# A change to a kernel

A Trainium2 kernel in Tile. Each change is traced through the code before it is run; then its result is given, and at the end why.

## The inputs

From the reference program:

~~~python
kernel_name = 'mk_conv_preact_d2_conv_nhwc32_825e79'
~~~

The reference program's inputs, by name, type and shape:

~~~text
x: float32 [16, 256, 32, 32]
L0_conv_pos_embedding: float32 [1, 1024, 256]
L0_conv_w_qkv: float32 [256, 384]
L0_conv_w_out: float32 [128, 256]
L0_conv_b_out: float32 [256]
L0_conv_w_ff1: float32 [256, 128]
L0_conv_b_ff1: float32 [128]
L0_conv_w_ff2: float32 [128, 256]
L0_conv_b_ff2: float32 [256]
L0_conv_g1: float32 [256]
L0_conv_beta1: float32 [256]
L0_conv_g2: float32 [256]
L0_conv_beta2: float32 [256]
L1_conv_rel_h: float32 [1, 256, 1, 32]
L1_conv_rel_w: float32 [1, 256, 32, 1]
L1_conv_gate_w: float32 [256, 256, 3]
L1_conv_gate_b: float32 [256]
L1_conv_in_proj_w: float32 [1024, 256]
L1_conv_conv_w: float32 [512, 1, 4]
L1_conv_conv_b: float32 [512]
L1_conv_x_proj_w: float32 [144, 512]
L1_conv_dt_proj_w: float32 [512, 16]
L1_conv_dt_proj_b: float32 [512]
L1_conv_A_log: float32 [512, 64]
L1_conv_D: float32 [512]
L1_conv_out_proj_w: float32 [256, 512]
~~~

## The kernel

This version passes the check below.

~~~python
from contextlib import ExitStack
from itertools import chain
import concourse.bass as bass
import concourse.tile as tile
from concourse import mybir
from concourse._compat import with_exitstack
from concourse.bass import ds, ts
from concourse.masks import make_identity
F32 = mybir.dt.float32
BF16 = mybir.dt.bfloat16
AF = mybir.ActivationFunctionType
ALU = mybir.AluOpType
AX = mybir.AxisListType
PSUM = bass.MemoryType.PSUM
DRAM = bass.MemoryType.DRAM
P = 128
C = 256
KC = C // P
L = 1024
HL = 512
NG = 16
HEADS, DH = 4, 32
INNER = HEADS * DH
NJ = L // P
DI = 512
ND = DI // P
NS = 64
RANK = 16
CONV = 4
TB = 512
NT = L // TB
SLOTS = 16
UNITS = ND * NT * 4 * 8
_COLS = {}
_n = 0
for _name, _w in (
    ("b_out", KC), ("b_ff2", KC), ("g1", KC), ("beta1", KC), ("g2", KC), ("beta2", KC),
    ("b_ff1", 1), ("conv_b", ND), ("dt_b", ND), ("D", ND),
    ("conv_w", ND * CONV), ("rel_h", KC * 32), ("rel_w", KC * 32), ("A_log", ND * NS),
):
    _COLS[_name] = (_n, _w)
    _n += _w
NV = _n
@with_exitstack
def attention_then_scan_kernel(
    ctx: ExitStack,
    tc: tile.TileContext,
    x: bass.AP,
    pos: bass.AP,
    w_qk: bass.AP,
    w_v: bass.AP,
    w_out: bass.AP,
    w_ff1: bass.AP,
    w_ff2: bass.AP,
    w_gate: bass.AP,
    w_in: bass.AP,
    w_x: bass.AP,
    w_dt: bass.AP,
    w_o: bass.AP,
    gate_bias: bass.AP,
    vecs: bass.AP,
    out: bass.AP,
):
    nc = tc.nc
    B = x.shape[0]
    def pool(name, bufs, **kw):
        return ctx.enter_context(tc.tile_pool(name=name, bufs=bufs, **kw))
    const = pool("const", 1)
    wts = pool("wts", 1)
    wide = pool("wide", 9)
    half = pool("half", 4)
    ptp = pool("ptp", 4)
    small = pool("small", 2)
    dutp = pool("dutp", 6)
    blk = pool("blk", 2)
    hst = pool("hst", 1)
    dram = pool("dram", 2, space=DRAM)
    dram1 = pool("dram1", 1, space=DRAM)
    aps = pool("aps", 4, space=PSUM)
    yps = pool("yps", 1, space=PSUM)
    accp = pool("accp", 1, space=PSUM)
    mm = pool("mm", 2, space=PSUM)
    def psum(name, dims=P):
        return mm.tile([P, HL], F32, name=name, tag="mm")[:dims]
    def work(name, n=L):
        return wide.tile([P, L + 2 + CONV], F32, name=name, tag="wide")[:, :n]
    def hwork(name):
        return half.tile([P, HL], F32, name=name, tag="half")
    def hs(h):
        return ts(h, HL)
    vec = const.tile([P, NV], F32, name="vec")
    nc.sync.dma_start(vec, vecs)
    def col(name, i=0, n=1):
        o, w = _COLS[name]
        assert i + n <= w
        return vec[:, o + i : o + i + n]
    gate_b = const.tile([1, C], F32, name="gate_b")
    nc.sync.dma_start(gate_b, gate_bias)
    one_row = const.tile([1, P], F32, name="one_row")
    nc.vector.memset(one_row, 1.0)
    ident = const.tile([P, P], F32, name="ident")
    make_identity(nc, ident)
    avg = const.tile([P, P], F32, name="avg")
    nc.vector.memset(avg, 1.0 / C)
    eps = const.tile([P, 1], F32, name="eps")
    nc.vector.memset(eps, 1e-5)
    cwh = const.tile([P, ND * CONV], F32, name="cwh")
    nc.vector.tensor_scalar(cwh, col("conv_w", 0, ND * CONV), 0.5, None, ALU.mult)
    cbh = const.tile([P, ND], F32, name="cbh")
    nc.vector.tensor_scalar(cbh, col("conv_b", 0, ND), 0.5, None, ALU.mult)
    a_neg = work("a_neg", ND * NS)
    nc.scalar.activation(a_neg, col("A_log", 0, ND * NS), AF.Exp)
    nc.vector.tensor_scalar(a_neg, a_neg, -1.0, None, ALU.mult)
    acol = const.tile([P, DI // 2], F32, name="acol")
    a2 = work("a2", 2 * P).rearrange("p (j n i) -> p j n i", j=2, i=2)
    for k in range(ND):
        ps = psum("acol_ps")[:, :64].rearrange("p (q s) -> p q s", q=4)
        nc.vector.memset(a2, 0.0)
        for j in range(2):
            nc.vector.tensor_copy(a2[:, j, :, j], a_neg[:, ts(k, NS)])
        for j in range(2):
            nc.tensor.matmul(
                ps, a2[:, j].rearrange("p n i -> p (n i)"),
                ident.rearrange("p (q j s) -> p q j s", q=4, j=2)[:, :, j],
                start=(j == 0), stop=(j == 1),
            )
        nc.scalar.copy(acol[:, ts(k, 64)].rearrange("p (q s) -> p q s", q=4), ps)
    pick = const.tile([P, 8, NS, 2], BF16, name="pick")
    for e in range(2):
        some = ident[ds(64 * e, 48), ds(64 * e, 48)].rearrange("p (r j i) -> p r i j", r=3, j=2)
        one = work("one", 16).rearrange("p (i j) -> p i j", j=2)[ds(64 * e, 48)]
        nc.vector.tensor_tensor(one, some[:, 0], some[:, 1], ALU.add)
        nc.vector.tensor_tensor(one, one, some[:, 2], ALU.add)
        nc.vector.tensor_copy(
            pick[ds(64 * e, 48)], one.unsqueeze(2).to_broadcast([48, 8, NS, 2])
        )
    par = const.tile([P, 2], F32, name="par")
    for j in range(2):
        nc.vector.tensor_reduce(par[:, j : j + 1], ident[:, j:P:2], AX.X, ALU.add)
    turn = const.tile([P, 4, 2, 64], F32, name="turn")
    nc.vector.memset(turn, 0.0)
    grid = ident.rearrange("p (m r) -> p m r", r=8)
    for e in range(4):
        for j in range(2):
            v = turn[:, e, j].rearrange("p (m e) -> p m e", e=4)[:, :, e]
            nc.vector.tensor_copy(v, grid[:, :, 2 * e + j])
    dsel = const.tile([P, ND, 2, 32], F32, name="dsel")
    nc.vector.memset(dsel, 0.0)
    one = work("one", 32).rearrange("p (j s) -> p j s", j=2)
    nc.vector.tensor_reduce(
        one, ident.rearrange("p (q j s) -> p j s q", q=4, j=2), AX.X, ALU.add
    )
    for k in range(ND):
        nc.vector.tensor_scalar(dsel[:, k, :, :16], one, col("D", k), None, ALU.mult)
    ones = dram1.tile([1, L], F32, name="ones", tag="ones")
    t = work("ones_s")[:1]
    nc.vector.memset(t, 1.0)
    nc.sync.dma_start(ones, t)
    rel = dram1.tile([C, L], F32, name="rel", tag="rel")
    for k in range(KC):
        t = work("rel_s").rearrange("p (i j) -> p i j", j=32)
        rh = col("rel_h", 32 * k, 32).unsqueeze(1).to_broadcast([P, 32, 32])
        rw = col("rel_w", 32 * k, 32).unsqueeze(2).to_broadcast([P, 32, 32])
        nc.vector.tensor_copy(t, rh)
        nc.vector.tensor_tensor(t, t, rw, ALU.add)
        nc.sync.dma_start(rel[ts(k, P), :], t)
    def weights(*specs):
        w = wts.tile([P, 4672], F32, name="w", tag="w")
        at, views = 0, []
        for src, k in specs:
            n = src.shape[-1]
            if k == 0:
                v = w[: src.shape[0], at : at + n]
                nc.sync.dma_start(v, src)
                at += n
            else:
                v = w[:, at : at + k * n].rearrange("p (k e) -> p k e", k=k)
                nc.sync.dma_start(v, src.rearrange("(k p) e -> p k e", p=P))
                at += k * n
            views.append(v)
        return views
    def grouped(ap):
        return ap.rearrange("p (h g t) -> p h g t", g=NG, t=2)
    def over_group(s):
        return s.unsqueeze(1).unsqueeze(3).to_broadcast([P, L // (2 * NG), NG, 2])
    def group_norm(src, dst):
        def sum_of(part, s, k):
            view = part.rearrange("p (h g t) -> p g h t", g=NG, t=2)
            nc.vector.tensor_reduce(s[:, k, :], view, AX.XY, ALU.add)
        def mean_of(s, name):
            m = psum(f"{name}_ps")[:, :NG]
            for k in range(KC):
                nc.tensor.matmul(m, avg, s[:, k, :], start=(k == 0), stop=(k == KC - 1))
            return m
        per = C / (C * L / NG)
        s = small.tile([P, KC, NG], F32, name="gn_s", tag="gn_s")
        sum_of(src[0], s, 0)
        yield 1.2
        sum_of(src[1], s, 1)
        m = mean_of(s, "gn_m")
        yield 1.2
        s = small.tile([P, KC, NG], F32, name="gn_q", tag="gn_s")
        qs = []
        nc.vector.tensor_scalar(m, m, per, None, ALU.mult)
        for k in range(KC):
            nc.vector.tensor_tensor(grouped(dst[k]), grouped(src[k]), over_group(m), ALU.subtract)
            q = work("gn_sq")
            nc.scalar.activation(q, dst[k], AF.Square)
            qs.append(q)
            yield 1.2
        sum_of(qs[0], s, 0)
        yield 1.2
        sum_of(qs[1], s, 1)
        del qs, q
        v = mean_of(s, "gn_v")
        yield 1.2
        nc.scalar.activation(v, v, AF.Ln, bias=eps, scale=per)
        nc.scalar.activation(v, v, AF.Exp, scale=-0.5)
        yield 1.5
        for k in range(KC):
            nc.vector.tensor_tensor(grouped(dst[k]), grouped(dst[k]), over_group(v), ALU.mult)
            yield 1.2
    def layer_norm(src, dst, g, b):
        def mean_of(parts, name):
            m = psum(name)
            for k in range(KC):
                nc.tensor.matmul(m, avg, parts[k], start=(k == 0), stop=(k == KC - 1))
            return m
        def centre(h, m):
            qs = []
            for k in range(KC):
                d = dst[k][:, hs(h)]
                nc.vector.tensor_tensor(d, src[k][:, hs(h)], m, ALU.subtract)
                q = hwork("ln_sq")
                nc.scalar.activation(q, d, AF.Square)
                qs.append(q)
            return qs
        m = mean_of([t[:, hs(0)] for t in src], "ln_m")
        yield 1
        q0 = centre(0, m)
        m = mean_of([t[:, hs(1)] for t in src], "ln_m")
        yield 1.2
        q1 = centre(1, m)
        vs = [mean_of(q0, "ln_v")]
        yield 1.2
        vs.append(mean_of(q1, "ln_v"))
        yield 1
        for v in vs:
            nc.scalar.activation(v, v, AF.Ln, bias=eps)
        for v in vs:
            nc.scalar.activation(v, v, AF.Exp, scale=-0.5)
        yield 2
        for h in range(2):
            for k in range(KC):
                d = dst[k][:, hs(h)]
                nc.vector.tensor_tensor(d, d, vs[h], ALU.mult)
                nc.scalar.activation(d, d, AF.Identity, bias=col(b, k), scale=col(g, k))
            yield 1.2
    state = [dict() for _ in range(B)]
    def load_x(b, src):
        xs = []
        for k in range(KC):
            t = work("xs")
            nc.sync.dma_start(t, src[ts(k, P), :])
            xs.append(t)
        return xs
    def store(dst, tiles):
        for k, t in enumerate(tiles):
            nc.sync.dma_start(dst[ts(k, P), :], t)
    def attention_layer(b):
        wqk_s, wv_s, wout_s, wff1_s, wff2_s = weights(
            (w_qk, KC), (w_v, KC), (w_out, 1), (w_ff1, KC), (w_ff2, 1)
        )
        xs = load_x(b, x[b])
        tok = load_x(b, pos)
        yield 1
        gn = [work("gn") for _ in range(KC)]
        yield from group_norm(xs, gn)
        for k in range(KC):
            nc.vector.tensor_tensor(tok[k], tok[k], gn[k], ALU.add)
            yield 1.4
        kept = dram.tile([C, L], F32, name="kept", tag="kept")
        store(kept, tok)
        xn = [work("xn") for _ in range(KC)]
        yield from layer_norm(tok, xn, "g1", "beta1")
        vv = []
        for g in range(2):
            t = work("vv").rearrange("p (j h e) -> p j h e", j=NJ // 2, h=HEADS)
            nc.vector.memset(t[:, :, :, DH:], 1.0)
            ps = psum("v_ps").rearrange("p (j e) -> p j e", j=NJ // 2)
            for j in range(NJ // 2):
                for k in range(KC):
                    nc.tensor.matmul(
                        ps[:, j, :], xn[k][:, ts(g * (NJ // 2) + j, P)], wv_s[:, k, :],
                        start=(k == 0), stop=(k == KC - 1),
                    )
            nc.scalar.copy(t[:, :, :, :DH], ps.rearrange("p j (h d) -> p j h d", h=HEADS))
            vv.append(t)
            yield 1
        def query_key(pair):
            qa, ka = work("qa"), work("ka")
            for e in range(2):
                nc.sync.dma_start(ka[2 * DH * e + DH : 2 * DH * e + DH + 1], ones)
            for hf in range(2):
                ps = psum("qk_ps")
                for k in range(KC):
                    nc.tensor.matmul(
                        ps, wqk_s[:, k, ts(pair, P)], xn[k][:, hs(hf)],
                        start=(k == 0), stop=(k == KC - 1),
                    )
                for e in range(2):
                    o = 2 * DH * e
                    nc.scalar.activation(
                        qa[o : o + DH, hs(hf)], ps[o : o + DH], AF.Copy, scale=DH**-0.5
                    )
                    nc.scalar.copy(ka[o : o + DH, hs(hf)], ps[o + DH : o + 2 * DH])
                    yield 1
            return qa, ka
        ao = sums = None
        av = None
        def evacuate(pair, hf, e):
            h, o = 2 * pair + e, 2 * DH * e
            nc.scalar.copy(ao[ts(h, DH), hs(hf)], av[o : o + DH])
            nc.scalar.copy(sums[ts(h, DH), hs(hf)], av[o + DH : o + 2 * DH])
        for pair in range(HEADS // 2):
            qa, ka = yield from query_key(pair)
            mx = small.tile([P, 2, NJ, 2], F32, name="mx", tag="mx")
            waiting = []
            def maxima():
                for s, e, c, hf in waiting:
                    nc.vector.tensor_reduce(mx[:, e, c, hf : hf + 1], s, AX.X, ALU.max)
                waiting.clear()
            for c in range(NJ):
                for hf in range(2):
                    maxima()
                    for e in range(2):
                        r = ds(2 * DH * e, DH)
                        s = psum("s_ps")
                        nc.tensor.matmul(s, qa[r, ts(c, P)], ka[r, hs(hf)], start=True, stop=True)
                        waiting.append((s, e, c, hf))
                    yield 1.2
            maxima()
            neg = small.tile([P, 2, NJ], F32, name="neg", tag="neg")
            nc.vector.tensor_reduce(neg, mx, AX.X, ALU.max, negate=True)
            for e in range(2):
                o = 2 * DH * e + DH
                for hf in range(2):
                    row = psum("row_ps", 1)
                    for c in range(NJ // 2):
                        i = hf * (NJ // 2) + c
                        nc.tensor.matmul(
                            row[:, ts(c, P)], neg[:, e, i : i + 1], ident, start=True, stop=True
                        )
                    nc.scalar.copy(qa[o : o + 1, hs(hf)], row)
                yield 1.2
            if pair == 0:
                ao, sums = work("ao"), work("sums")
            for hf in range(2):
                pts = []
                def values(j):
                    for e in range(2):
                        nc.tensor.matmul(
                            av[ts(e, 2 * DH)],
                            vv[j // (NJ // 2)][:, j % (NJ // 2), 2 * pair + e, :], pts[e],
                            start=(j == 0), stop=(j == NJ - 1),
                        )
                    pts.clear()
                for j in range(NJ):
                    if j == 1:
                        av = accp.tile([P, HL], F32, name="av", tag="av")
                    if pts:
                        values(j - 1)
                    for e in range(2):
                        r = ds(2 * DH * e, DH + 1)
                        s = psum("st_ps")
                        nc.tensor.matmul(s, ka[r, ts(j, P)], qa[r, hs(hf)], start=True, stop=True)
                        pt = ptp.tile([P, HL], F32, name="pt", tag="pt")
                        nc.scalar.activation(pt, s, AF.Exp)
                        pts.append(pt)
                    if j == 0 and hf == 1:
                        evacuate(pair, 0, 1)
                    yield 1.2
                values(NJ - 1)
                evacuate(pair, hf, 0)
                yield 1
            evacuate(pair, 1, 1)
            yield 1
        den = dram.tile([2, HEADS, L], F32, name="den", tag="den")
        nc.sync.dma_start(den[0], sums[::DH, :])
        few = small.tile([P, HEADS * L // P], F32, name="few", tag="few")
        rows = [den[i].rearrange("h (p c) -> (h p) c", c=HEADS * L // P) for i in range(2)]
        nc.sync.dma_start(few, rows[0])
        tok = load_x(b, kept)
        yield 1
        yield 1
        nc.vector.reciprocal(few, few)
        yield 0.5
        nc.sync.dma_start(rows[1], few)
        for h in range(HEADS):
            nc.sync.dma_start(sums[ts(h, DH)], den[1, h : h + 1].partition_broadcast(DH))
        yield 1
        yield 1
        yield 1
        outs = []
        for hf in range(2):
            nc.vector.tensor_tensor(ao[:, hs(hf)], ao[:, hs(hf)], sums[:, hs(hf)], ALU.mult)
            for k in range(KC):
                for i, ps in outs:
                    if i == k:
                        t = tok[k][:, hs(0)]
                        nc.vector.scalar_tensor_tensor(t, ps, col("b_out", k), t, ALU.add, ALU.add)
            outs.clear()
            for k in range(KC):
                ps = psum("o_ps")
                nc.tensor.matmul(ps, wout_s[:, 0, ts(k, P)], ao[:, hs(hf)], start=True, stop=True)
                outs.append((k, ps))
            yield 1.5
        for k, ps in outs:
            t = tok[k][:, hs(1)]
            nc.vector.scalar_tensor_tensor(t, ps, col("b_out", k), t, ALU.add, ALU.add)
        del outs, ps
        yield 1.2
        xs = load_x(b, x[b])
        xn = [work("xn2") for _ in range(KC)]
        yield from layer_norm(tok, xn, "g2", "beta2")
        hdn = work("hdn")
        f1 = []
        for hf in range(2):
            nc.vector.tensor_tensor(xs[hf], xs[hf], tok[hf], ALU.add)
            ps = psum("f1_ps")
            for k in range(KC):
                nc.tensor.matmul(
                    ps, wff1_s[:, k, :], xn[k][:, hs(hf)], start=(k == 0), stop=(k == KC - 1)
                )
            f1.append(ps)
            yield 1.5
        for hf in range(2):
            nc.scalar.activation(hdn[:, hs(hf)], f1[hf], AF.Gelu, bias=col("b_ff1"))
        yield 2
        outs = []
        for hf in range(3):
            for k, ps in enumerate(outs):
                t = xs[k][:, hs(hf - 1)]
                nc.vector.scalar_tensor_tensor(t, ps, col("b_ff2", k), t, ALU.add, ALU.add)
            outs = []
            for k in range(KC if hf < 2 else 0):
                ps = psum("f2_ps")
                nc.tensor.matmul(ps, wff2_s[:, 0, ts(k, P)], hdn[:, hs(hf)], start=True, stop=True)
                outs.append(ps)
            yield 1.2
        state[b]["xs"] = xs
        xr = dram.tile([C, L], F32, name="xr", tag="xr")
        state[b]["xr"] = xr
        store(xr, xs)
    def scan_inputs(b):
        st = state[b]
        wx_s, win_s, wdt_s, wg_s = weights(
            (w_x, ND), (w_in, KC), (w_dt, 0), (w_gate.rearrange("c t o -> c (t o)"), KC)
        )
        wg_s = wg_s.rearrange("p k (t o) -> p k t o", t=3)
        xs = st.pop("xs")
        xp = [work("xp", L + 2) for _ in range(KC)]
        body = [t[:, 1 : L + 1] for t in xp]
        for t in xp:
            nc.vector.memset(t[:, 0:1], 0.0)
            nc.vector.memset(t[:, L + 1 : L + 2], 0.0)
        yield from group_norm(xs, body)
        del xs
        rels = load_x(b, rel)
        yield 1
        for k in range(KC):
            nc.vector.tensor_tensor(body[k], body[k], rels[k], ALU.add)
            yield 1.4
        del rels
        zs = dram.tile([DI, L], F32, name="zs", tag="zs")
        ready = []
        def finish_z():
            for d, hf, z, t, ps in ready:
                nc.vector.scalar_tensor_tensor(z[:, hs(hf)], t, 1.0, ps, ALU.add, ALU.mult)
                if hf == 1:
                    nc.sync.dma_start(zs[ts(d, P), :], z)
            ready.clear()
        for d in range(ND):
            z = work("z")
            for hf in range(2):
                finish_z()
                ps = psum("z_ps")
                for k in range(KC):
                    nc.tensor.matmul(
                        ps, win_s[:, k, ds(DI + d * P, P)], body[k][:, hs(hf)],
                        start=(k == 0), stop=(k == KC - 1),
                    )
                t = hwork("z_t")
                nc.scalar.activation(t, ps, AF.Tanh, scale=0.5)
                ready.append((d, hf, z, t, ps))
                yield 1
        del z, t, ps
        us, ups = [], []
        ud = dram.tile([DI, L], F32, name="ud", tag="ud")
        gs = dram.tile([C, L], F32, name="gs", tag="gs")
        def project(d, hf):
            if hf == 0:
                ups.append(work("up", L + CONV - 1))
                nc.vector.memset(ups[d][:, : CONV - 1], 0.0)
                us.append(work("u"))
            ps = psum("u_ps")
            for k in range(KC):
                nc.tensor.matmul(
                    ps, win_s[:, k, ts(d, P)], body[k][:, hs(hf)],
                    start=(k == 0), stop=(k == KC - 1),
                )
            last = d * CONV + CONV - 1
            nc.scalar.copy(ups[d][:, ds(CONV - 1 + hf * HL, HL)], ps)
            nc.scalar.activation(
                us[d][:, hs(hf)], ps, AF.Identity,
                bias=cbh[:, d : d + 1], scale=cwh[:, last : last + 1],
            )
        def tap(d, t):
            i = d * CONV + t
            u = us[d]
            nc.vector.scalar_tensor_tensor(
                u, ups[d][:, t : t + L], cwh[:, i : i + 1], u, ALU.mult, ALU.add
            )
        gates = {}
        def gate(o, hf, q):
            if (hf, q) == (0, 0):
                gates["g"] = work("g")
            if q == 0:
                gates["ps"] = psum("g_ps")
            g, ps = gates["g"], gates["ps"]
            first = o * HL + hf * 2 + q
            for i in range(3 * KC):
                k, t = divmod(i, 3)
                nc.tensor.matmul(
                    ps[:, ts(q, C)], xp[k][:, ds(first + t, P, 4)], wg_s[:, k, t, :],
                    start=(i == 0), stop=False,
                )
            nc.tensor.matmul(ps[:, ts(q, C)], one_row, gate_b, start=False, stop=True)
            if q == 1:
                nc.scalar.activation(g[:, hs(hf)], ps, AF.Tanh, scale=0.5)
                if hf == 1:
                    nc.sync.dma_start(gs[ts(o, P), :], g)
        finish_z()
        project(0, 0)
        yield 1
        project(0, 1)
        yield 1
        for d in range(ND):
            for t in range(2):
                tap(d, t)
                if d + 1 < ND:
                    project(d + 1, t)
                yield 1.6
            tap(d, 2)
            nc.scalar.activation(ups[d][:, :L], us[d], AF.Tanh)
            gate(d // 2, d % 2, 0)
            yield 1.6
            nc.vector.scalar_tensor_tensor(us[d], ups[d][:, :L], 1.0, us[d], ALU.add, ALU.mult)
            ups[d] = None
            nc.sync.dma_start(ud[ts(d, P), :], us[d])
            gate(d // 2, d % 2, 1)
            yield 1.6
        gates.clear()
        del xp, body
        dt, bc = work("dt"), work("bc")
        for hf in range(2):
            for dst, lo, n in ((dt, 0, RANK), (bc, RANK, 2 * NS)):
                ps = psum("x_ps", n)
                for d in range(ND):
                    nc.tensor.matmul(
                        ps, wx_s[:, d, lo : lo + n], us[d][:, hs(hf)],
                        start=(d == 0), stop=(d == ND - 1),
                    )
                nc.scalar.copy(dst[:n, hs(hf)], ps)
                yield 1.2
        rows = dram.tile([2 * NS, L], F32, name="rows", tag="rows")
        nc.sync.dma_start(rows, bc)
        dps = dram.tile([ND * 3 * P, L], BF16, name="dps", tag="dps")
        dus = dram.tile([ND * NT * P, TB], F32, name="dus", tag="dus")
        dpv = dps.rearrange("(k q e p x) t -> k p e q x t", k=ND, q=4, e=2, p=3)
        duv = dus.rearrange("(k t d) c -> k d t c", k=ND, t=NT)
        def begin(d, hf):
            ps = psum("d_ps")
            nc.tensor.matmul(ps, wdt_s[:, ts(d, P)], dt[:RANK, hs(hf)], start=True, stop=True)
            e, s = hwork("sp_e"), hwork("sp_s")
            nc.scalar.activation(e, ps, AF.Abs, bias=col("dt_b", d))
            nc.scalar.activation(e, e, AF.Exp, scale=-1.0)
            nc.scalar.activation(s, e, AF.Copy, bias=1.0)
            nc.scalar.activation(ps, ps, AF.Relu, bias=col("dt_b", d))
            return ps, e, s
        def rest(ps, e, s):
            nc.vector.scalar_tensor_tensor(ps, s, 1.0, ps, ALU.subtract, ALU.subtract)
            nc.vector.tensor_tensor(ps, ps, e, ALU.subtract)
        items = [begin(0, 0)]
        yield 1.2
        for d in range(ND):
            items.append(begin(d, 1))
            rest(*items[0])
            yield 1.5
            rest(*items[1])
            for ps, e, s in items:
                nc.scalar.activation(s, s, AF.Ln)
            yield 1.7
            pc = [ptp.tile([P, L], BF16, name="pc", tag="pt") for _ in range(3)]
            for hf, (ps, e, s) in enumerate(items):
                nc.vector.tensor_tensor(ps, s, ps, ALU.subtract)
                nc.scalar.copy(pc[0][:, hs(hf)], ps)
            yield 1.4
            du = work("du")
            for hf, (ps, e, s) in enumerate(items):
                nc.vector.tensor_tensor(du[:, hs(hf)], us[d][:, hs(hf)], ps, ALU.mult)
            nc.sync.dma_start(duv[d], du.rearrange("d (t c) -> d t c", t=NT))
            yield 1.4
            for hf, (ps, e, s) in enumerate(items):
                nc.vector.tensor_tensor(ps, ps, pc[0][:, hs(hf)], ALU.subtract)
                nc.scalar.copy(pc[1][:, hs(hf)], ps)
            yield 1.4
            for hf, (ps, e, s) in enumerate(items):
                nc.vector.tensor_tensor(pc[2][:, hs(hf)], ps, pc[1][:, hs(hf)], ALU.subtract)
            items, ps, e, s = [], None, None, None
            for p in range(3):
                for e in range(2):
                    nc.sync.dma_start(dpv[d, p, e], pc[p][e:P:2])
            if d + 1 < ND:
                items = [begin(d + 1, 0)]
            yield 1.4
        st.update(zs=zs, gs=gs, ud=ud, rows=rows, dps=dps, dus=dus)
        st["ys"] = dram.tile([DI, L], F32, name="ys", tag="ys")
        yield 1
    GATE = 17.0
    def gate_and_store(b):
        st = state[b]
        (wo_s,) = weights((w_o, ND))
        ys, zs = [], []
        for src, dst in (("ys", ys), ("zs", zs)):
            for d in range(ND):
                t = work("y")
                nc.sync.dma_start(t, st[src][ts(d, P), :])
                dst.append(t)
        yield 1
        yield 1
        for d in range(ND):
            nc.vector.tensor_tensor(ys[d], ys[d], zs[d], ALU.mult)
            yield 1.3
        del zs, t
        gs, xs = load_x(b, st["gs"]), load_x(b, st["xr"])
        ready = []
        def finish():
            for o, hf, ps in ready:
                nc.vector.scalar_tensor_tensor(ps, gs[o][:, hs(hf)], 1.0, ps, ALU.add, ALU.mult)
                t = xs[o][:, hs(hf)]
                nc.vector.scalar_tensor_tensor(t, ps, 0.25, t, ALU.mult, ALU.add)
                if hf == 1:
                    nc.sync.dma_start(out[b, ts(o, P), :], xs[o])
            ready.clear()
        for o in range(KC):
            for hf in range(2):
                ps = psum("m_ps")
                for q in range(2):
                    first = o * HL + hf * 2 + q
                    for d in range(ND):
                        nc.tensor.matmul(
                            ps[:, ts(q, C)], ys[d][:, ds(first, P, 4)], wo_s[:, d, :],
                            start=(d == 0), stop=(d == ND - 1),
                        )
                    if q == 0:
                        finish()
                    yield 1.1
                ready.append((o, hf, ps))
        finish()
        yield 1
        st.clear()
    units = [
        (b, t, k, q, i)
        for b in range(B) for t in range(NT) for k in range(ND) for q in range(4) for i in range(8)
    ]
    blocks, loaded, decays = {}, {}, {}
    now = {}
    def load(n):
        b, t, k, q, i = units[n]
        st = state[b]
        if (k, q, i) == (0, 0, 0):
            bt = blk.tile([P, TB], F32, name="bt", tag="bt")
            ct = blk.tile([P, TB], F32, name="ct", tag="ct")
            for v, lo in ((bt, 0), (ct, NS)):
                src = st["rows"][lo : lo + NS, ts(t, TB)]
                nc.sync.dma_start(v, src.unsqueeze(1).to_broadcast([NS, 2, TB]))
            blocks[b, t] = {"bt": bt, "ct": ct}
        if i == 0:
            pieces = blk.tile([P, TB], BF16, name="pieces", tag="pieces")
            for e in range(2):
                src = st["dps"][ds(((k * 4 + q) * 2 + e) * 48, 48), ts(t, TB)]
                nc.sync.dma_start(pieces[ds(64 * e, 48)], src)
            blocks[b, t, k, q] = pieces
        if (q, i) == (0, 4):
            u = blk.tile([P, TB], F32, name="u_y", tag="u_y")
            nc.sync.dma_start(u, st["ud"][ts(k, P), ts(t, TB)])
            blocks[b, t, k] = u
        du = dutp.tile([P, 2, TB], F32, name="dub", tag="dub")
        src = st["dus"][ts(k * NT + t, P)].rearrange(
            "(q j i e) c -> q i j (e c)", q=4, j=2, i=8
        )[q, i]
        nc.sync.dma_start(
            du.rearrange("p e c -> p (e c)"),
            src.unsqueeze(0).to_broadcast([NS, 2, 2 * TB]),
        )
        loaded[n] = du
    def inputs(n):
        b, t = units[n][:2]
        for e in range(2):
            v = loaded[n][:, e, :]
            nc.gpsimd.tensor_tensor(v, v, blocks[b, t]["bt"], ALU.mult)
    def decay(n):
        b, t, k, q, i = units[n]
        pieces = blocks[b, t, k, q]
        decays[n] = [aps.tile([P, TB], F32, name="a", tag="a") for _ in range(2)]
        for e, a in enumerate(decays[n]):
            r = ds(64 * e, 48)
            w = pick[r, i].rearrange("p n j -> p (n j)")
            nc.tensor.matmul(a, w, pieces[r], start=True, stop=True)
        for e, a in enumerate(decays[n]):
            at = 64 * k + 16 * q + 2 * i + e
            nc.scalar.activation(a, a, AF.Exp, scale=acol[:, at : at + 1])
    def scan(n, e):
        b, t, k, q, i = units[n]
        if (i, e) == (0, 0):
            if (t, k, q) == (0, 0, 0):
                now["last"] = blk.tile([P, DI // 2], F32, name="last", tag="last")
            now["h", q % 2] = hst.tile([P, SLOTS, TB], F32, name=f"h{q % 2}", tag=f"h{q % 2}")
        at = 64 * k + 16 * q + 2 * i + e
        first = now["last"][:, at : at + 1] if t else 0.0
        nc.vector.tensor_tensor_scan(
            now["h", q % 2][:, 2 * i + e, :], decays[n][e], loaded[n][:, e, :], first,
            ALU.mult, ALU.add,
        )
        if e == 1:
            del decays[n], loaded[n]
    def spread_c(b, t):
        if t == 0:
            now["cd"] = hst.tile([P, TB // 16, P], F32, name="cd", tag="cd")
            nc.gpsimd.memset(now["cd"], 0.0)
        ct = blocks[b, t]["ct"].rearrange("p (a c e) -> p a c e", c=4, e=4)
        for c in range(4):
            for j in range(2):
                nc.scalar.activation(
                    now["cd"][:, :, 40 * c + j : 40 * c + j + 7 : 2], ct[:, :, c],
                    AF.Identity, scale=par[:, j : j + 1],
                )
    def outputs(b, t, k, q):
        if q == 0:
            now["yb"] = yps.tile([P, HL], F32, name="yb", tag="yb")
        cd, yb, hbuf = now["cd"], now["yb"], now["h", q % 2]
        u = blocks[b, t, k]
        own, rows = ds(256, 256), ds(32 * q, 32)
        if t == 0:
            nc.scalar.copy(now["last"][:, ds(64 * k + 16 * q, 16)], hbuf[:, :, TB - 1])
        for half in range(2):
            for s in range(4):
                for c in range(4):
                    for g in range(4):
                        at = 256 * half + 64 * s + 16 * g + 4 * c
                        nc.tensor.matmul(
                            yb[ts(g, 32), ts(s, 64)],
                            cd[:, at // 16, ts(c, 32)], hbuf[:, :, at : at + 4],
                            start=(c == 0), stop=(c == 3),
                        )
                if s % 2 == 0:
                    yield
            y2 = blk.tile([P, 256], F32, name="y2", tag="y2")
            nc.scalar.copy(y2, yb[:, :256])
            yield
            for s in range(4):
                cols = ds(256 + 64 * s, 64)
                for j in range(2):
                    nc.tensor.matmul(
                        yb[ts(j, 32), cols], dsel[rows, k, j],
                        u[rows, ds(256 * half + 64 * s, 64)], start=True, stop=False,
                    )
                for e in range(4):
                    for j in range(2):
                        nc.tensor.matmul(
                            yb[32 * j : 32 * j + 16, cols],
                            y2[:, 64 * s + e : 64 * s + 64 : 4], turn[:, e, j],
                            start=False, stop=(e == 3),
                        )
            yo = blk.tile([64, 256], F32, name="yo", tag="yo")
            nc.scalar.copy(yo, yb[:64, own])
            for j in range(2):
                nc.sync.dma_start(
                    state[b]["ys"][ds(k * P + 32 * q + 16 * j, 16), ds(t * TB + 256 * half, 256)],
                    yo[32 * j : 32 * j + 16],
                )
            if half == 0:
                yield
        if q == 3:
            del blocks[b, t, k]
    def prepare(b):
        return chain(attention_layer(b), scan_inputs(b))
    steps = sum(prepare(0))
    AHEAD, START = 5, 8
    for n in range(AHEAD):
        load(n)
    for n in range(2):
        inputs(n)
        decay(n)
    running = []
    side, rate, due = iter(()), 0.0, 0.0
    for n, (b, t, k, q, i) in enumerate(units):
        at = n % UNITS
        if at == 0:
            parts, total = [], 0
            if b > 0:
                parts.append(gate_and_store(b - 1))
                total += GATE
            if b + 1 < B:
                parts.append(prepare(b + 1))
                total += steps
            side = chain(*parts)
            rate, due = total / (UNITS - AHEAD - START - 2), 0.0
        if at == UNITS - AHEAD:
            for _ in side:
                pass
        if n + AHEAD < len(units):
            load(n + AHEAD)
        if n + 2 < len(units):
            inputs(n + 2)
        scan(n, 0)
        if at >= START:
            due += rate
            while due > 0.0:
                due -= next(side, 1e9)
        scan(n, 1)
        if n + 2 < len(units):
            decay(n + 2)
        for g in list(running):
            if next(g, g) is g:
                running.remove(g)
        if i == 0 and n > 0:
            g = outputs(*units[n - 1][:4])
            next(g)
            running.append(g)
        if (k, q, i) == (0, 0, 6):
            spread_c(b, t)
    for g in running:
        for _ in g:
            pass
    for _ in outputs(*units[-1][:4]):
        pass
    for _ in gate_and_store(B - 1):
        pass
    last = {}
    order = mybir.DependencyInfo(mybir.DependencyClass.NoSync, mybir.DependencyReason.DATA)
    queues = (
        mybir.EngineType.PE, mybir.EngineType.Activation,
        mybir.EngineType.DVE, mybir.EngineType.Pool,
    )
    for ins in list(nc.cur_bb.bb.instructions):
        if ins.engine in queues:
            if ins.engine in last:
                tc.add_manual_dep(ins, last[ins.engine], order, reason="program order")
            last[ins.engine] = ins.name
def kernel(**inputs):
    import numpy as np
    import concourse.bacc as bacc
    from concourse.bass_utils import run_bass_kernel_spmd
    a0 = {k[8:]: np.asarray(v) for k, v in inputs.items() if k.startswith("L0_conv_")}
    a1 = {k[8:]: np.asarray(v) for k, v in inputs.items() if k.startswith("L1_conv_")}
    x = np.asarray(inputs["x"])
    B = x.shape[0]
    def by_part(v, k):
        return v.reshape(k, P, -1).transpose(1, 0, 2).reshape(P, -1)
    qkv = a0["w_qkv"].reshape(C, 3, HEADS, DH)
    parts = {
        "b_out": by_part(a0["b_out"], KC), "b_ff2": by_part(a0["b_ff2"], KC),
        "g1": by_part(a0["g1"], KC), "beta1": by_part(a0["beta1"], KC),
        "g2": by_part(a0["g2"], KC), "beta2": by_part(a0["beta2"], KC),
        "b_ff1": by_part(a0["b_ff1"], 1),
        "conv_b": by_part(a1["conv_b"], ND), "dt_b": by_part(a1["dt_proj_b"], ND),
        "D": by_part(a1["D"], ND), "conv_w": by_part(a1["conv_w"], ND),
        "rel_h": by_part(a1["rel_h"], KC), "rel_w": by_part(a1["rel_w"], KC),
        "A_log": by_part(a1["A_log"], ND),
    }
    arrays = {
        "x": x.reshape(B, C, L),
        "pos": a0["pos_embedding"][0].T,
        "w_qk": qkv[:, :2].transpose(0, 2, 1, 3).reshape(C, 2 * INNER),
        "w_v": qkv[:, 2].reshape(C, INNER),
        "w_out": a0["w_out"],
        "w_ff1": a0["w_ff1"],
        "w_ff2": a0["w_ff2"],
        "w_gate": a1["gate_w"].transpose(1, 2, 0),
        "w_in": a1["in_proj_w"].T,
        "w_x": a1["x_proj_w"].T,
        "w_dt": a1["dt_proj_w"].T,
        "w_o": a1["out_proj_w"].T,
        "gate_bias": a1["gate_b"][None],
        "vecs": np.concatenate([parts[n] for n in _COLS], axis=1),
    }
    arrays = {f"in_{k}_dram": np.ascontiguousarray(v) for k, v in arrays.items()}
    nc = bacc.Bacc("TRN2", target_bir_lowering=False, num_devices=1)
    args = [
        nc.dram_tensor(k, v.shape, mybir.dt.from_np(v.dtype), kind="ExternalInput").ap()
        for k, v in arrays.items()
    ]
    args.append(nc.dram_tensor("out_0_dram", (B, C, L), F32, kind="ExternalOutput").ap())
    with tile.TileContext(nc) as tc:
        attention_then_scan_kernel(tc, *args)
    r = run_bass_kernel_spmd(nc, [arrays], core_ids=[0])
    return r.results[0]["out_0_dram"].reshape(x.shape)
~~~

## The check

Each version is built for the chip and then run in the instruction-level simulator with its race detector on. The run must end, and the outputs must be finite and agree with the reference within bounds. A version can fail by a data race, a semaphore race, a deadlock, NaN or inf, wrong values, a read of memory that it has not written, or a refusal by the build. The simulator fills memory that was never written with NaN and refuses most reads of bytes that still belong to an earlier tile. Tile gives a tile its slot at its first write; tiles of one tag take their slots in the order in which the code first writes them, while other ready work may be reordered; a deadlock over slots is found when the kernel is built.

## Change 1, to the kernel above

~~~diff
--- before.py
+++ after.py
@@ -137,21 +137,10 @@
     par = const.tile([P, 2], F32, name="par")
     for j in range(2):
         nc.vector.tensor_reduce(par[:, j : j + 1], ident[:, j:P:2], AX.X, ALU.add)
-    turn = const.tile([P, 4, 2, 64], F32, name="turn")
-    nc.vector.memset(turn, 0.0)
-    grid = ident.rearrange("p (m r) -> p m r", r=8)
+    turn = const.tile([P, 4, 2, 16], F32, name="turn")
+    grid = ident.rearrange("p (m e j) -> p e j m", e=4, j=2)
     for e in range(4):
-        for j in range(2):
-            v = turn[:, e, j].rearrange("p (m e) -> p m e", e=4)[:, :, e]
-            nc.vector.tensor_copy(v, grid[:, :, 2 * e + j])
-    dsel = const.tile([P, ND, 2, 32], F32, name="dsel")
-    nc.vector.memset(dsel, 0.0)
-    one = work("one", 32).rearrange("p (j s) -> p j s", j=2)
-    nc.vector.tensor_reduce(
-        one, ident.rearrange("p (q j s) -> p j s q", q=4, j=2), AX.X, ALU.add
-    )
-    for k in range(ND):
-        nc.vector.tensor_scalar(dsel[:, k, :, :16], one, col("D", k), None, ALU.mult)
+        nc.vector.tensor_copy(turn[:, e], grid[:, e])
     ones = dram1.tile([1, L], F32, name="ones", tag="ones")
     t = work("ones_s")[:1]
     nc.vector.memset(t, 1.0)
@@ -627,22 +616,27 @@
         st.update(zs=zs, gs=gs, ud=ud, rows=rows, dps=dps, dus=dus)
         st["ys"] = dram.tile([DI, L], F32, name="ys", tag="ys")
         yield 1
-    GATE = 17.0
+    GATE = 22.6
     def gate_and_store(b):
         st = state[b]
         (wo_s,) = weights((w_o, ND))
-        ys, zs = [], []
-        for src, dst in (("ys", ys), ("zs", zs)):
-            for d in range(ND):
-                t = work("y")
-                nc.sync.dma_start(t, st[src][ts(d, P), :])
-                dst.append(t)
+        def channels(name, d):
+            t = work("y")
+            nc.sync.dma_start(t, st[name][ts(d, P), :])
+            return t
+        ys = [channels("ys", d) for d in range(ND)]
+        uz = [(channels("ud", d), channels("zs", d)) for d in range(2)]
         yield 1
         yield 1
         for d in range(ND):
-            nc.vector.tensor_tensor(ys[d], ys[d], zs[d], ALU.mult)
-            yield 1.3
-        del zs, t
+            u, z = uz[d]
+            nc.vector.scalar_tensor_tensor(ys[d], u, col("D", d), ys[d], ALU.mult, ALU.add)
+            yield 1.4
+            nc.vector.tensor_tensor(ys[d], ys[d], z, ALU.mult)
+            if d + 2 < ND:
+                uz.append((channels("ud", d + 2), channels("zs", d + 2)))
+            yield 1.4
+        del uz, u, z
         gs, xs = load_x(b, st["gs"]), load_x(b, st["xr"])
         ready = []
         def finish():
@@ -692,10 +686,6 @@
                 src = st["dps"][ds(((k * 4 + q) * 2 + e) * 48, 48), ts(t, TB)]
                 nc.sync.dma_start(pieces[ds(64 * e, 48)], src)
             blocks[b, t, k, q] = pieces
-        if (q, i) == (0, 4):
-            u = blk.tile([P, TB], F32, name="u_y", tag="u_y")
-            nc.sync.dma_start(u, st["ud"][ts(k, P), ts(t, TB)])
-            blocks[b, t, k] = u
         du = dutp.tile([P, 2, TB], F32, name="dub", tag="dub")
         src = st["dus"][ts(k * NT + t, P)].rearrange(
             "(q j i e) c -> q i j (e c)", q=4, j=2, i=8
@@ -714,8 +704,8 @@
         b, t, k, q, i = units[n]
         pieces = blocks[b, t, k, q]
         decays[n] = [aps.tile([P, TB], F32, name="a", tag="a") for _ in range(2)]
-        for e, a in enumerate(decays[n]):
-            r = ds(64 * e, 48)
+        for e in (1, 0):
+            a, r = decays[n][e], ds(64 * e, 48)
             w = pick[r, i].rearrange("p n j -> p (n j)")
             nc.tensor.matmul(a, w, pieces[r], start=True, stop=True)
         for e, a in enumerate(decays[n]):
@@ -747,11 +737,11 @@
                     AF.Identity, scale=par[:, j : j + 1],
                 )
     def outputs(b, t, k, q):
-        if q == 0:
+        if (k, q) == (0, 0):
             now["yb"] = yps.tile([P, HL], F32, name="yb", tag="yb")
+            nc.vector.memset(now["yb"][:, 256:], 0.0)
         cd, yb, hbuf = now["cd"], now["yb"], now["h", q % 2]
-        u = blocks[b, t, k]
-        own, rows = ds(256, 256), ds(32 * q, 32)
+        out4 = yb[:, 256:].rearrange("p (a j m e) -> p a e j m", a=2, j=2, e=4)
         if t == 0:
             nc.scalar.copy(now["last"][:, ds(64 * k + 16 * q, 16)], hbuf[:, :, TB - 1])
         for half in range(2):
@@ -764,36 +754,32 @@
                             cd[:, at // 16, ts(c, 32)], hbuf[:, :, at : at + 4],
                             start=(c == 0), stop=(c == 3),
                         )
-                if s % 2 == 0:
+                if s == 1:
                     yield
             y2 = blk.tile([P, 256], F32, name="y2", tag="y2")
             nc.scalar.copy(y2, yb[:, :256])
             yield
-            for s in range(4):
-                cols = ds(256 + 64 * s, 64)
-                for j in range(2):
+            for e in range(4):
+                for s in range(4):
                     nc.tensor.matmul(
-                        yb[ts(j, 32), cols], dsel[rows, k, j],
-                        u[rows, ds(256 * half + 64 * s, 64)], start=True, stop=False,
+                        out4[32 * s : 32 * s + 16, half, e],
+                        y2[:, 64 * s + e : 64 * s + 64 : 4], turn[:, e],
+                        start=True, stop=True,
                     )
-                for e in range(4):
-                    for j in range(2):
-                        nc.tensor.matmul(
-                            yb[32 * j : 32 * j + 16, cols],
-                            y2[:, 64 * s + e : 64 * s + 64 : 4], turn[:, e, j],
-                            start=False, stop=(e == 3),
-                        )
-            yo = blk.tile([64, 256], F32, name="yo", tag="yo")
-            nc.scalar.copy(yo, yb[:64, own])
+            if half == 0:
+                yield
+        yo = blk.tile([P, 256], F32, name="yo", tag="yo")
+        nc.scalar.copy(yo, yb[:, 256:])
+        yield
+        to = state[b]["ys"][ds(k * P + 32 * q, 32), ts(t, TB)].rearrange(
+            "(j i) (a s c) -> s j i a c", j=2, a=2, s=4
+        )
+        for s in range(4):
             for j in range(2):
                 nc.sync.dma_start(
-                    state[b]["ys"][ds(k * P + 32 * q + 16 * j, 16), ds(t * TB + 256 * half, 256)],
-                    yo[32 * j : 32 * j + 16],
+                    to[s, j],
+                    yo[32 * s : 32 * s + 16].rearrange("p (a j c) -> p j a c", a=2, j=2)[:, j],
                 )
-            if half == 0:
-                yield
-        if q == 3:
-            del blocks[b, t, k]
     def prepare(b):
         return chain(attention_layer(b), scan_inputs(b))
     steps = sum(prepare(0))
~~~

### Trace

1. The hunks, in order.
   - Constants: `turn` goes from [P,4,2,64] to [P,4,2,16] with no memset. `dsel` and its `work("one", 32)` are dropped.
   - `gate_and_store`: `GATE` is 22.6, D·u is added on DVE, and `ud` is read back from DRAM through the "wide" tag.
   - `load`: the `u_y` tile and its `blocks[b, t, k]` entry go.
   - `decay`: the two matmuls are issued for e = 1, then e = 0 (tag "a").
   - `outputs`: one `yb` per (b,t), a DVE memset of its upper 256 columns, new matmul outputs `out4`, a single `yo` [P,256], and eight stores per (k,q). Yields move.

2. `turn` coverage. `grid = ident.rearrange("p (m e j) -> p e j m", e=4, j=2)` gives m = 128/8 = 16. `turn[:, e]` is [P,2,16] and so is `grid[:, e]`. Four copies, e = 0..3, write all 128 elements per partition. Element (e,j,m) selects partition 8m+2e+j, as the old nonzero columns did. The lost memset leaves no unwritten byte.

3. Meaning of the new product. `spread_c` puts C at cd column 40c+j+2e', which within `ts(c, 32)` is row 8c+2e'+j. In quadrant g the partition is 8(4g+c)+2e'+j, so m = 4g+c. `y2[:, 64 * s + e : 64 * s + 64 : 4]` is [128,16], one column per slot. Against `turn[:, e]` it yields [16,2,16] = (slot, j, m) at time 4m+e of the 64-block s. `out4` splits 256 columns as a=2, j=2, m=16, e=4, so column 128a+64j+4m+e receives it. For half=1, s=3, e=3, j=1, m=15 this is partition 96+slot, column 255 of the upper part, the last one. Shapes agree and nothing leaves the bank.

4. Store. `to` splits 32 rows as (j i) and 512 columns as (a s c) with c = 64, so `to[s, j]` is [16,2,64]. The source `yo[32s:32s+16]` viewed as (a j c) and indexed by j is also [16,2,64]. Time is 256a+64s+c and channel is 128k+32q+16j+slot, as in the old store. Across t, k, q, s and j every `ys` byte is written. The partition stays in dim 0 on the SBUF side.

5. Do rows 16..31 of each quadrant reach `nc.scalar.copy(yo, yb[:, 256:])` unwritten? The matmuls write only 16 rows per quadrant. `nc.vector.memset(now["yb"][:, 256:], 0.0)` writes all 128 partitions at (k,q) = (0,0), and the tile lives until the next (b,t). A 4-byte VectorE write to PSUM is legal. Those rows are never stored anyway.

6. Can `start=True` destroy stored parts? The Trainium skill's PSUM page states that `first_mm` clears bits over the bank and written quadrants, never data. The upper-half matmuls are all single (`start=True, stop=True`), so they accumulate nothing. Lower-half groups run c = 0..3 with g in separate quadrants, and the only yield there is after all of s = 1. No foreign start falls inside an open group. Half 0's columns 256..383 survive half 1's starts. Every yb matmul now has K = 128, so the old `dsel` row-tile mix in this bank disappears.

7. Does DVE's memset meet PE or ACT in the bank? The old `yb` was last read by the `yo` copy of (3,3). Generator steps: i=0 half 0 s0-1; i=1 s2-3 and y2; i=2 turns; i=3 half 1 s0-1; i=4 s2-3 and y2; i=5 turns and the `yo` copy; i=6 stores. The next (0,0) generator starts at the following group's i=0, after all of that. The memset is the first write and waits for the slot's release; later PE writes to `yb` are ordered behind it by the tile's bank-level dependencies. No compute engine is asked to wait on something later in program order.

8. Other buffers of that timing. `cd` is last read at i=4, before `spread_c` at i=6. For `now["h", q % 2]`, the reused parity is written two groups later. `now["last"]` is copied in the first step, unchanged. At a batch boundary the last stores for b-1 occur at at=6, and `gate_and_store(b - 1)` first advances at at=8, so its `ys` loads are traced after all writers and carry RAW dependencies. At the very end, `for _ in outputs(*units[-1][:4])` runs out before the gate.

9. `decay`. First writes are now e=1, then e=0, over four slots of "a". `decay(n + 2)` follows `scan(n, 0)` and `scan(n, 1)`, so units n+1 and n+2 hold four tiles. Each matmul writes its own tile, hence its own bank, although row starts 64 and 0 differ. The list still indexes a by e, and the scale column uses e. No cycle arises.

10. The D term. The old path added D·u before the z product. Now `scalar_tensor_tensor(ys[d], u, col("D", d), ys[d], ALU.mult, ALU.add)` gives u·D+ys, with `col("D", d)` matching channels 128d+p. `ud` receives `us[d]` after the silu step, the same source as `u_y`. All operands are fp32 SBUF [P,L] plus a [P,1] scalar.

11. Is "wide" (9) exceeded? ys 4 plus two pairs makes 8. After d=0, u2 takes the ninth slot and z2 waits for u0 or z0, whose DVE readers precede it. `uz` still holds u0 in Python; does that pin the slot? Releases depend on accessors: the passing `attention_layer` keeps xs, gn, tok, xn and vv bound, 10 wide tiles, under 9 slots. At gs/xs there are 4+4 live.

12. `ud` is a DRAM tile, from the pool `dram`. `chain(*parts)` traces the gate of b-1 before `prepare(b + 1)`, so the reads of b-1's `ud` come earlier.

13. `GATE`: 2+4·2.8+8·1.1+1 = 23.0 against 22.6. It only paces; 243 increments over a divisor of 241, and the flush at `at == UNITS - AHEAD`, finish the side work before `load` needs it. Removing `del blocks[b, t, k]` matches the removed entry, and no reader remains. SBUF use falls.

14. Weighing. No fault was found in any hunk. The riskiest new access is the [P,256] PSUM read including rows that no matmul writes, closed by the memset of `yb[:, 256:]`; next is u2/z2 slot reuse, closed by the d=0 DVE reads preceding it. The forecast is a pass.

Verdict before the run: it passes the check (chance of passing: 88 in 100).

### Result

The version passed the check. It also gave the right result on a Trainium2 chip.

## Why change 1 passed

A near version produced NaN or inf:

~~~text
NonfiniteError: ys_1459 has 16384 nan elements, 12.5%
~~~

From that version to this one:

~~~diff
--- before.py
+++ after.py
@@ -755,5 +755,5 @@
                             start=(c == 0), stop=(c == 3),
                         )
-                if s % 2 == 0:
+                if s == 1:
                     yield
             y2 = blk.tile([P, 256], F32, name="y2", tag="y2")
~~~

The weakest place is the hand-over of `ys` between batches. `gate_and_store(b - 1)` may advance once `if at >= START:` holds, with `START` 8, and in that trip `next(side, 1e9)` comes before `for g in list(running)`. Tile orders accesses as the code traces them, so the last `ys` stores must be traced earlier.

With `if s == 1:` the generator of (k,q) = (3,3) makes six yields per group. Both `yo` copy and its yield fall at i = 5, and the stores fall at i = 6. That is `at` = 6, two trips before the gate.

With `if s % 2 == 0:` there are eight yields. The `yo` copy falls at i = 7 and the stores at `at` = 8, behind the gate's loads in the same trip. The load of channels 384 to 511 then reads unwritten DRAM. The message fits exactly: the group at t = 1 stores 32 × 512 = 16384 elements, and one load covers 128 × 1024 = 131072, of which that is 12.5%.

The kernel before the change also had `if s % 2 == 0:`, but it had no yield between copy and stores, so its last stores fell at `at` = 7. The deciding rule comes from the code's trip order and from Tile's tracking of dependencies by access history.

The trace in hindsight. Step 8 decided it: stores "at at=6" against a gate that "first advances at at=8". Step 7's yield schedule, which it relies on, recounts correctly. The near version's run confirms that this margin carries the result. Step 14 ranked the [P,256] PSUM read and slot reuse as riskiest and left the `ys` hand-over out, although step 8 had closed it. Step 11 leaned on the passing kernel's bound names for how slots are released. The pass settles that doubt, together with the PSUM rows without a matmul, and the chip run gave the right result.

To carry over. When a yield is added to or removed from a generator interleaved with others, count the trip in which its last store is traced, and check that it precedes the first trip in which another generator loads those bytes, including the order of the calls within one trip.
